# A change to a kernel

A Trainium2 kernel in Tile for eight cores. Each change is traced through the code before it is run; then its result is given, and at the end why.

## The inputs

The reference program's inputs, by name, type and shape, before any split over the cores:

~~~text
x: bfloat16 [16, 256, 32, 32]
L0_conv_gamma: bfloat16 [256]
L0_conv_beta: bfloat16 [256]
L0_conv_w_qkv: bfloat16 [768, 256]
L0_conv_b_qkv: bfloat16 [768]
L0_conv_w_proj: bfloat16 [256, 256]
L0_conv_b_proj: bfloat16 [256]
L1_conv_w1: bfloat16 [1, 2, 3, 3]
L1_conv_b1: bfloat16 [1]
L1_conv_w2: bfloat16 [1, 1, 3, 3]
L1_conv_b2: bfloat16 [1]
L2_conv_gn_w: bfloat16 [256]
L2_conv_gn_b: bfloat16 [256]
L2_conv_wq: bfloat16 [256, 256]
L2_conv_bq: bfloat16 [256]
L2_conv_wk: bfloat16 [256, 256]
L2_conv_bk: bfloat16 [256]
L2_conv_wv: bfloat16 [256, 256]
L2_conv_bv: bfloat16 [256]
L2_conv_wp: bfloat16 [256, 256]
L2_conv_bp: bfloat16 [256]
L3_conv_Wq: bfloat16 [32, 256]
L3_conv_bq: bfloat16 [32]
L3_conv_Wk: bfloat16 [32, 256]
L3_conv_bk: bfloat16 [32]
L3_conv_Wv: bfloat16 [256, 256]
L3_conv_bv: bfloat16 [256]
L3_conv_gamma: bfloat16 [1]
~~~

## The kernel

This version passes the check below.

~~~python
import numpy as np
from concourse import mybir
from concourse.libnrt import PhysicalAddress, get_dma_mask_from_physical, logical_to_physical_core_id
BF = mybir.dt.bfloat16
F32 = mybir.dt.float32
ALU = mybir.AluOpType
AF = mybir.ActivationFunctionType
AX = mybir.AxisListType
EPS = 1e-5
def input_shard_spec():
    return {"x": (("core_a", "core_b", "hbm"), None, None, None)}
class Kern:
    def __init__(self, tc, ins, outs):
        self.tc, self.nc, self.ins, self.out = tc, tc.nc, ins, outs[0]
    def load(self, cst):
        nc, ins = self.nc, self.ins
        self.xs = [cst.tile([128, 2, 1024], BF, name=f"x{b}") for b in range(2)]
        xin = ins["x"]
        def xload(b, k, eng):
            eng.dma_start(out=self.xs[b][:, k], in_=xin[b, 128 * k:128 * (k + 1)].rearrange("p h w -> p (h w)"))
        def wload(name, n, eng):
            t = cst.tile([128, n, 256], BF, name="w_" + name)
            eng.dma_start(out=t[:], in_=ins[name].rearrange("(a p) c -> p a c", p=128))
            return t
        def col(name, eng, n=2):
            t = cst.tile([128, n], BF, name="c_" + name)
            eng.dma_start(out=t[:], in_=ins[name].rearrange("(k p) -> p k", p=128))
            return t
        SP, ACT = nc.sync, nc.scalar
        xload(0, 0, SP)
        xload(0, 1, ACT)
        self.wqkv = wload("L0_conv_w_qkv", 6, SP)
        self.wproj = wload("L0_conv_w_proj", 2, ACT)
        gam0 = col("L0_conv_gamma", SP)
        bet0 = col("L0_conv_beta", ACT)
        self.bqkv = col("L0_conv_b_qkv", SP, 6)
        self.bprow = cst.tile([1, 256], BF, name="bprow")
        ACT.dma_start(out=self.bprow[:], in_=ins["L0_conv_b_proj"].rearrange("(a b) -> a b", a=1))
        rows = cst.tile([1, 32], BF, name="rows")
        SP.dma_start(out=rows[:, 0:18], in_=ins["L1_conv_w1"].rearrange("a b c d -> a (b c d)"))
        SP.dma_start(out=rows[:, 18:27], in_=ins["L1_conv_w2"].rearrange("a b c d -> a (b c d)"))
        SP.dma_start(out=rows[:, 27:28], in_=ins["L1_conv_b1"].rearrange("(a b) -> a b", a=1))
        SP.dma_start(out=rows[:, 28:29], in_=ins["L1_conv_b2"].rearrange("(a b) -> a b", a=1))
        SP.dma_start(out=rows[:, 29:30], in_=ins["L3_conv_gamma"].rearrange("(a b) -> a b", a=1))
        self.rows = rows
        self.wq2 = wload("L2_conv_wq", 2, SP)
        self.wk2 = wload("L2_conv_wk", 2, SP)
        self.wv2 = wload("L2_conv_wv", 2, SP)
        self.wp2 = wload("L2_conv_wp", 2, SP)
        xload(1, 0, SP)
        xload(1, 1, SP)
        self.wv3 = wload("L3_conv_Wv", 2, SP)
        self.wqk3 = cst.tile([32, 2, 256], BF, name="wqk3")
        SP.dma_start(out=self.wqk3[:, 0], in_=ins["L3_conv_Wq"][:, :])
        SP.dma_start(out=self.wqk3[:, 1], in_=ins["L3_conv_Wk"][:, :])
        gam2 = col("L2_conv_gn_w", SP)
        bet2 = col("L2_conv_gn_b", SP)
        self.bq2 = col("L2_conv_bq", SP)
        self.bv2 = col("L2_conv_bv", SP)
        self.bp2 = col("L2_conv_bp", SP)
        self.bv3 = col("L3_conv_bv", SP)
        self.bqk = cst.tile([32, 2], BF, name="bqk")
        SP.dma_start(out=self.bqk[:, 0:1], in_=ins["L3_conv_bq"].rearrange("(p a) -> p a", a=1))
        SP.dma_start(out=self.bqk[:, 1:2], in_=ins["L3_conv_bk"].rearrange("(p a) -> p a", a=1))
        self.gam = {0: gam0, 2: gam2}
        self.bet = {0: bet0, 2: bet2}
    def consts(self, cst, stg):
        nc = self.nc
        g = nc.gpsimd
        self.cst, self.stg = cst, stg
        self.ident = cst.tile([128, 128], BF, name="ident")
        nc.vector.memset(self.ident[:], 0.0)
        g.affine_select(out=self.ident[:], in_=self.ident[:], compare_op=ALU.not_equal, fill=1.0, base=0,
                        pattern=[[-1, 128]], channel_multiplier=1)
        self.gm = cst.tile([128, 128], F32, name="gm")
        nc.vector.memset(self.gm[:], 0.0)
        for b in range(4):
            nc.vector.memset(self.gm[32 * b:32 * b + 32, 32 * b:32 * b + 32], 1.0 / 32)
        self.mhalf = cst.tile([128, 2], F32, name="mhalf")
        g.memset(self.mhalf[:], -0.5)
        self.ones1 = cst.tile([1, 128], BF, name="ones1")
        nc.vector.memset(self.ones1[:], 1.0)
        ew = 450
        e = stg.tile([128, 3, 480], BF, name="e")
        nc.vector.memset(e[:], 0.0)
        for d in range(3):
            g.affine_select(out=e[:, d, 0:ew], in_=e[:, d, 0:ew], compare_op=ALU.not_equal, fill=1.0, base=161,
                            pattern=[[-1, ew]], channel_multiplier=1)
        ev = e[:].rearrange("p d (a b) -> p d a b", b=32)
        self.e = e
        self.warm()
        g.memset(ev[:, 0, :, 0:1], 0.0)
        g.memset(ev[:, 2, :, 1:2], 0.0)
        self.e = e
        self.vs = []
        for i in range(2):
            v = cst.tile([128, 8, 258], BF, name=f"v{i}")
            g.memset(v[:, :, 256:257], 1.0)
            self.vs.append(v)
        self.rec = cst.tile([128, 2, 3, 8], F32, name="rec")
        self.A, self.tb, self.Bm = {}, {}, {}
    def fold_a(self, wq, wk, name):
        nc = self.nc
        t = self.cst.tile([128, 2, 256], BF, name=name)
        ps = self.psg.tile([128, 512], F32, tag="G")
        for k in range(2):
            for o in range(2):
                nc.tensor.matmul(ps[:, 256 * k:256 * k + 256], lhsT=wq[:, o, 128 * k:128 * k + 128],
                                 rhs=wk[:, o, :], start=(o == 0), stop=(o == 1))
        nc.scalar.activation(t[:].rearrange("p a c -> p (a c)"), ps[:], AF.Copy)
        return t
    def fold_cols(self, w, vec, name, add=None):
        nc = self.nc
        t = self.cst.tile([128, 2], F32, name=name)
        ps = self.psc.tile([128, 512], F32, tag="C")
        for j in range(2):
            for o in range(2):
                nc.tensor.matmul(ps[:, j:j + 1], lhsT=w[:, o, 128 * j:128 * j + 128], rhs=vec[:, o:o + 1],
                                 start=(o == 0), stop=(o == 1))
        if add is None:
            nc.scalar.activation(t[:], ps[:, 0:2], AF.Copy)
        else:
            nc.vector.tensor_add(t[:], ps[:, 0:2], add[:])
        return t
    def transpose_w(self, w, name):
        nc = self.nc
        t = self.cst.tile([128, 2, 256], BF, name=name)
        ps = self.psu.tile([128, 2, 256], BF, tag="U")
        for a in range(2):
            for b in range(2):
                nc.tensor.transpose(ps[:, b, 128 * a:128 * a + 128], w[:, a, 128 * b:128 * b + 128], self.ident[:])
        nc.scalar.activation(t[:], ps[:], AF.Copy)
        return t
    def fold_b(self, wv, wpT, name):
        return self.fold_a(wv, wpT, name)
    def warm(self):
        ps = self.pss.tile([128, 1024], F32, tag="S")
        for i in range(9):
            self.nc.tensor.matmul(ps[:, 0:450], lhsT=self.e[:, 0, 0:128], rhs=self.e[:, 0, 0:450], start=True, stop=True)
    def setup0(self):
        wqkv, bqkv = self.wqkv, self.bqkv
        self.A[0] = self.fold_a(wqkv[:, 0:2], wqkv[:, 2:4], "A0")
        self.tb[0] = self.fold_cols(wqkv[:, 2:4], bqkv[:, 0:2], "tb0")
    def setup0b(self):
        nc = self.nc
        wqkv, bqkv = self.wqkv, self.bqkv
        self.wpT0 = self.transpose_w(self.wproj, "wpT0")
        self.Bm[0] = self.fold_b(wqkv[:, 4:6], self.wpT0, "Bm0")
        bvb = self.stg.tile([128, 2, 128], BF, name="bvb")
        for v in range(2):
            nc.gpsimd.tensor_copy(bvb[:, v], bqkv[:, 4 + v:5 + v].to_broadcast([128, 128]))
        ps = self.psg.tile([128, 512], F32, tag="G")
        for v in range(2):
            nc.tensor.matmul(ps[:, 0:256], lhsT=bvb[:, v], rhs=self.wpT0[:, v], start=(v == 0), stop=False)
        nc.tensor.matmul(ps[:, 0:256], lhsT=self.ones1[:], rhs=self.bprow[:], start=False, stop=True)
        self.vb0 = self.cst.tile([128, 2, 256], F32, name="vb0")
        for i in range(2):
            nc.scalar.activation(self.vb0[:, i], ps[:, 0:256], AF.Copy)
    def setup1(self):
        nc, cst = self.nc, self.cst
        ps = self.psc.tile([128, 512], F32, tag="C")
        nc.tensor.matmul(ps[:, 0:30], lhsT=self.ones1[:], rhs=self.rows[:, 0:30], start=True, stop=True)
        sc = cst.tile([128, 32], F32, name="sc")
        nc.vector.tensor_copy(sc[:, 0:30], ps[:, 0:30])
        self.b1, self.gam3 = sc[:, 27:28], sc[:, 29:30]
        self.nb2 = cst.tile([128, 1], F32, name="nb2")
        nc.vector.tensor_scalar(self.nb2[:], sc[:, 28:29], -1.0, None, ALU.mult)
        self.kt = []
        for ch in range(3):
            ps = self.psg.tile([128, 512], F32, tag="G")
            si = self.stg.tile([128, 9, 128], BF, tag="si", bufs=2)
            for t in range(9):
                dh, dw = t // 3 - 1, t % 3 - 1
                wi = 9 * ch + t
                if t % 3 != 2:
                    nc.scalar.activation(si[:, t], self.ident[:], AF.Copy, scale=sc[:, wi:wi + 1])
                else:
                    nc.vector.tensor_scalar(si[:, t], self.ident[:], sc[:, wi:wi + 1], None, ALU.mult)
            for t in range(9):
                dh, dw = t // 3 - 1, t % 3 - 1
                st = 33 + 32 * dh + dw
                nc.tensor.matmul(ps[:, 0:384], lhsT=si[:, t], rhs=self.e[:, dw + 1, st:st + 384], start=(t == 0), stop=(t == 8))
            kt = cst.tile([128, 3, 128], BF, name=f"kt{ch}")
            nc.scalar.activation(kt[:].rearrange("p a c -> p (a c)"), ps[:, 0:384], AF.Copy,
                                 scale=1.0 / 256 if ch == 0 else 1.0)
            self.kt.append(kt)
    def setup2(self):
        self.A[2] = self.fold_a(self.wq2, self.wk2, "A2")
        yield 0.5
        self.tb[2] = self.fold_cols(self.wk2, self.bq2, "tb2")
        wpT2 = self.transpose_w(self.wp2, "wpT2")
        yield 0.4
        self.Bm[2] = self.fold_b(self.wv2, wpT2, "Bm2")
        self.pb2 = self.fold_cols(wpT2, self.bv2, "pb2", add=self.bp2)
        yield 0.6
    def setup3(self):
        nc, cst = self.nc, self.cst
        self.wvT3 = self.transpose_w(self.wv3, "wvT3")
        self.wqkT = cst.tile([128, 2, 2, 4, 32], BF, name="wqkT")
        ps = self.psu.tile([128, 2, 2, 32], BF, tag="U")
        for i in range(2):
            for k in range(2):
                nc.tensor.transpose(ps[:, i, k, :], self.wqk3[:, i, 128 * k:128 * k + 128], self.ident[0:32, 0:32])
        for c in range(4):
            nc.vector.tensor_copy(self.wqkT[:, :, :, c, :], ps[:])
        rep = self.stg.tile([32, 4, 32], BF, name="rep")
        for c in range(4):
            nc.vector.tensor_copy(rep[:, c], self.ident[0:32, 0:32])
        ps = self.psc.tile([128, 512], F32, tag="C")
        nc.tensor.matmul(ps[:, 0:2], lhsT=rep[:].rearrange("p a b -> p (a b)"), rhs=self.bqk[:], start=True, stop=True)
        self.bqk3 = cst.tile([128, 2], F32, name="bqk3")
        nc.vector.tensor_copy(self.bqk3[:], ps[:, 0:2])
        self.gbv3 = cst.tile([128, 2], F32, name="gbv3")
        nc.vector.tensor_scalar(self.gbv3[:], self.bv3[:], self.gam3, None, ALU.mult)
        yield 0.5
    def group_norm(self, x, lay, pool, res, lat=(0.0, 0.0)):
        nc = self.nc
        mv = pool.tile([128, 2, 2], F32, tag="mv")
        for k in range(2):
            st = pool.tile([128, 2, 6], F32, tag="bnst", bufs=2)
            for c in range(2):
                nc.vector.bn_stats(st[:, c], x[:, k, 512 * c:512 * c + 512])
            nc.vector.bn_aggr(mv[:, k], st[:].rearrange("p a b -> p (a b)"))
            nc.vector.scalar_tensor_tensor(mv[:, k, 1:2], mv[:, k, 0:1], mv[:, k, 0:1], mv[:, k, 1:2], ALU.mult, ALU.add)
        yield lat[0]
        ps = self.psc.tile([128, 512], F32, tag="C")
        nc.tensor.matmul(ps[:, 0:4], lhsT=self.gm[:], rhs=mv[:].rearrange("p a b -> p (a b)"), start=True, stop=True)
        gs = pool.tile([128, 2, 2], F32, tag="gs")
        nc.vector.tensor_copy(gs[:].rearrange("p a b -> p (a b)"), ps[:, 0:4])
        va = pool.tile([128, 2], F32, tag="va")
        nc.vector.tensor_mul(va[:], gs[:, :, 0], gs[:, :, 0])
        nc.vector.scalar_tensor_tensor(va[:], gs[:, :, 1], EPS, va[:], ALU.add, ALU.subtract)
        nc.gpsimd.tensor_tensor(va[:], va[:], self.mhalf[:], ALU.pow)
        s = pool.tile([128, 2], F32, tag="s")
        t = pool.tile([128, 2], F32, tag="t")
        nc.vector.tensor_mul(s[:], va[:], self.gam[lay][:])
        nc.vector.tensor_mul(t[:], gs[:, :, 0], s[:])
        nc.vector.tensor_sub(t[:], self.bet[lay][:], t[:])
        h = pool.tile([128, 2, 1024], BF, tag="h")
        for nh in range(2):
            for k in range(2):
                sl = slice(512 * nh, 512 * nh + 512)
                nc.vector.tensor_scalar(h[:, k, sl], x[:, k, sl], s[:, k:k + 1], t[:, k:k + 1], ALU.mult, ALU.add)
        yield lat[1]
        res.append(h)
    def attn_scores(self, b, h, lay, pool, res):
        nc = self.nc
        A, Bm = self.A[lay], self.Bm[lay]
        T = pool.tile([128, 2, 1024], BF, tag="T")
        for nh in range(2):
            ps = self.pss.tile([128, 2, 512], F32, tag="S")
            for j in range(2):
                for k in range(2):
                    nc.tensor.matmul(ps[:, j], lhsT=A[:, k, 128 * j:128 * j + 128], rhs=h[:, k, 512 * nh:512 * nh + 512],
                                     start=(k == 0), stop=(k == 1))
                if j == 0:
                    nc.scalar.activation(T[:, j, 512 * nh:512 * nh + 512], ps[:, j], AF.Identity, bias=self.tb[lay][:, j:j + 1])
                else:
                    nc.vector.tensor_scalar(T[:, j, 512 * nh:512 * nh + 512], ps[:, j], self.tb[lay][:, j:j + 1], None, ALU.add)
                yield 0.53
        P = pool.tile([128, 8, 1024], BF, tag="P")
        V = self.vs[b]
        for m in range(8):
            ps = self.pss.tile([128, 1024], F32, tag="S")
            for k in range(2):
                w = h[:, k, 128 * m:128 * m + 128]
                for nh in range(2):
                    nc.tensor.matmul(ps[:, 512 * nh:512 * nh + 512], lhsT=w, rhs=T[:, k, 512 * nh:512 * nh + 512],
                                     start=(k == 0), stop=(k == 1))
            nc.scalar.activation(P[:, m], ps[:], AF.Exp, scale=1.0 / 16)
            if m % 2 == 1:
                pv = self.psg.tile([128, 512], F32, tag="G")
                for i in range(2):
                    for k in range(2):
                        mm = m - 1 + i
                        nc.tensor.matmul(pv[:, 256 * i:256 * i + 256], lhsT=h[:, k, 128 * mm:128 * mm + 128], rhs=Bm[:, k],
                                         start=(k == 0), stop=(k == 1))
                dst = V[:, m - 1:m + 1, 0:256]
                if lay == 0:
                    nc.vector.tensor_add(dst, pv[:].rearrange("p (a c) -> p a c", a=2), self.vb0[:])
                else:
                    nc.vector.tensor_copy(dst, pv[:].rearrange("p (a c) -> p a c", a=2))
                yield 0.55
            yield 1.05
        res += [P, V]
    def pv(self, P, V, n, r):
        nc = self.nc
        u = self.psu.tile([128, 512], F32, tag="U")
        for m in range(8):
            nc.tensor.matmul(u[:, 0:257], lhsT=P[:, m, 128 * n:128 * n + 128], rhs=V[:, m, 0:257],
                             start=(m == 0), stop=(m == 7))
        nc.vector.reciprocal(r, u[:, 256:257])
        return u
    def layer0(self, b, pool, res):
        nc = self.nc
        x = self.xs[b]
        xT = pool.tile([128, 8, 256], BF, tag="xT")
        def xt():
            for q in range(2):
                xps = self.psu.tile([128, 4, 256], BF, tag="U")
                for i in range(4):
                    for k in range(2):
                        m = 4 * q + i
                        nc.tensor.transpose(xps[:, i, 128 * k:128 * k + 128], x[:, k, 128 * m:128 * m + 128], self.ident[:])
                nc.scalar.activation(xT[:, 4 * q:4 * q + 4], xps[:], AF.Copy)
        if b == 0:
            xt()
            self.setup0()
        hs = []
        yield from self.group_norm(x, 0, pool, hs, (0.0, 0.0) if b == 0 else (3.0, 4.0))
        h, = hs
        if b:
            xt()
        else:
            self.setup0b()
        att = []
        yield from self.attn_scores(b, h, 0, pool, att)
        P, V = att
        y = pool.tile([128, 8, 256], BF, tag="y")
        ys = pool.tile([128, 8], F32, tag="ys")
        ym = pool.tile([128, 8], F32, tag="ym")
        for n in range(8):
            r = self.rec[:, b, 0, n:n + 1]
            u = self.pv(P, V, n, r)
            nc.vector.scalar_tensor_tensor(y[:, n], u[:, 0:256], r, xT[:, n], ALU.mult, ALU.add,
                                           accum_out=ys[:, n:n + 1])
            if n % 2 == 1:
                nc.vector.tensor_reduce(ym[:, n - 1:n + 1], y[:, n - 1:n + 1], AX.X, ALU.max)
            yield 1.05
        res += [y, ys, ym]
    def conv(self, ps, src, kt, start, stop):
        nc = self.nc
        for t in range(3):
            nc.tensor.matmul(ps, lhsT=kt[:, t], rhs=src[:, 2 - t:10 - t], start=(start and t == 0), stop=(stop and t == 2))
    def layer1(self, b, y, ys, ym, pool, res):
        nc = self.nc
        cin = pool.tile([128, 3, 10], BF, tag="cin")
        nc.gpsimd.memset(cin[:], 0.0)
        nc.vector.tensor_copy(cin[:, 0, 1:9], ys[:])
        nc.vector.tensor_copy(cin[:, 1, 1:9], ym[:])
        w12 = pool.tile([128, 8], F32, tag="w12")
        nc.vector.scalar_tensor_tensor(w12[:], ys[:], 1.0 / 256, ym[:], ALU.mult, ALU.add)
        yield 2.5
        ps = self.psc.tile([128, 512], F32, tag="C")
        self.conv(ps[:, 0:8], cin[:, 0], self.kt[0], True, False)
        self.conv(ps[:, 0:8], cin[:, 1], self.kt[1], False, True)
        w3 = pool.tile([128, 8], F32, tag="w3")
        nc.vector.tensor_scalar(w3[:], ps[:, 0:8], self.b1, 0.0, ALU.add, ALU.max)
        nc.vector.tensor_add(cin[:, 2, 1:9], w12[:], w3[:])
        yield 2.5
        ps = self.psc.tile([128, 512], F32, tag="C")
        self.conv(ps[:, 0:8], cin[:, 2], self.kt[2], True, True)
        w = pool.tile([128, 8], F32, tag="w")
        nc.scalar.activation(w[:], ps[:, 0:8], AF.Exp, scale=-1.0, bias=self.nb2[:])
        nc.vector.tensor_scalar(w[:], w[:], 1.0, None, ALU.add)
        nc.vector.reciprocal(w[:], w[:])
        dg = pool.tile([128, 8, 128], BF, tag="dg", bufs=1)
        for n in range(8):
            nc.vector.tensor_scalar(dg[:, n], self.ident[:], w[:, n:n + 1], None, ALU.mult)
        yield 4.0
        z = self.xs[b]
        for k in range(2):
            ps = self.pss.tile([128, 8, 128], F32, tag="S")
            for n in range(8):
                nc.tensor.matmul(ps[:, n], lhsT=y[:, n, 128 * k:128 * k + 128], rhs=dg[:, n], start=True, stop=True)
            nc.scalar.activation(z[:, k].rearrange("p (a c) -> p a c", c=128), ps[:], AF.Copy)
            yield 0.55
        res.append(z)
    def back(self, ub, n0, nt):
        ps = self.psg.tile([128, 2, 128 * nt], BF, tag="G")
        for k in range(2):
            for i in range(nt):
                self.nc.tensor.transpose(ps[:, k, 128 * i:128 * i + 128], ub[:, n0 + i, 128 * k:128 * k + 128], self.ident[:])
        return ps
    def layer2(self, b, z, pool, res, lag):
        nc = self.nc
        hs = []
        yield from self.group_norm(z, 2, pool, hs, (4.0, 5.0))
        h, = hs
        att = []
        yield from self.attn_scores(b, h, 2, pool, att)
        P, V = att
        ub = pool.tile([128, 8, 256], BF, tag="xT")
        z3 = pool.tile([128, 2, 1024], BF, tag="h")
        q4 = pool.tile([128, 1024], BF, tag="q4")
        def back(n0, nt):
            ps = self.back(ub, n0, nt)
            sl = slice(128 * n0, 128 * (n0 + nt))
            for k in range(2):
                nc.vector.scalar_tensor_tensor(z3[:, k, sl], ps[:, k], self.pb2[:, k:k + 1], z[:, k, sl], ALU.add, ALU.add)
        for n in range(8):
            r = self.rec[:, b, 1, n:n + 1]
            u = self.pv(P, V, n, r)
            nc.scalar.activation(ub[:, n], u[:, 0:256], AF.Copy, scale=r)
            yield 1.05
            if n in (3, 5):
                back(*((0, 4) if n == 3 else (4, 2)))
                yield 0.3
        yield lag
        self.query3(z3, q4, 0)
        back(6, 2)
        yield 0.3
        yield from self.values3(b, z3, 0)
        res += [z3, q4]
    def values3(self, b, z3, half):
        nc, V = self.nc, self.vs[b]
        pv = self.pss.tile([128, 4, 256], F32, tag="S")
        for i in range(4):
            m = 4 * half + i
            for k in range(2):
                nc.tensor.matmul(pv[:, i], lhsT=z3[:, k, 128 * m:128 * m + 128], rhs=self.wvT3[:, k],
                                 start=(k == 0), stop=(k == 1))
            if i % 2:
                dst = V[:, 4 * half + i - 1:4 * half + i + 1, 0:256]
                if half == 0 or i == 1:
                    nc.scalar.activation(dst, pv[:, i - 1:i + 1], AF.Copy, scale=self.gam3)
                else:
                    nc.vector.tensor_scalar(dst, pv[:, i - 1:i + 1], self.gam3, None, ALU.mult)
            yield 0.27
    def query3(self, z3, q4, nh):
        nc = self.nc
        ps = self.psg.tile([128, 512], F32, tag="G")
        for k in range(2):
            nc.tensor.matmul(ps[:], lhsT=self.wqkT[:, 0, k].rearrange("p a d -> p (a d)"),
                             rhs=z3[:, k, 512 * nh:512 * nh + 512], start=(k == 0), stop=(k == 1))
        nc.vector.tensor_scalar(q4[:, 512 * nh:512 * nh + 512], ps[:], self.bqk3[:, 0:1], None, ALU.add)
    def layer3(self, b, z3, q4, pool, tiles, done):
        nc = self.nc
        kg = pool.tile([128, 256], BF, tag="kg")
        ps = self.psc.tile([128, 512], F32, tag="C")
        for k in range(2):
            for g in range(4):
                nc.tensor.matmul(ps[32 * g:32 * g + 32, 0:256], lhsT=self.wqkT[:, 1, k, 0], rhs=z3[:, k, 256 * g:256 * g + 256],
                                 start=(k == 0), stop=(k == 1))
        nc.scalar.activation(kg[:], ps[:, 0:256], AF.Identity, bias=self.bqk3[:, 1:2])
        yield 0.3
        V = self.vs[b]
        P = pool.tile([128, 8, 1024], BF, tag="P")
        ub = pool.tile([128, 8, 256], BF, tag="xT")
        def scores(qt):
            ps = [self.pss.tile([128, 4, 256], F32, tag="S", name=f"sc{g}") for g in range(2)]
            for i in range(2):
                for g in range(4):
                    nc.tensor.matmul(ps[g // 2][:, 2 * (g % 2) + i], lhsT=kg[32 * g:32 * g + 32, 128 * i:128 * i + 128],
                                     rhs=q4[32 * g:32 * g + 32, 256 * qt:256 * qt + 256], start=True, stop=True)
            for g in range(2):
                dst = P[:, 4 * g:4 * g + 4, 256 * qt:256 * qt + 256]
                nc.scalar.activation(dst, ps[g][:], AF.Exp, scale=float(32 ** -0.5))
                nc.vector.tensor_scalar(dst, dst, float(np.exp(-10.0)), float(np.exp(10.0)), ALU.max, ALU.min)
        def finish(i):
            k0, nk, t0, w, out = tiles[i]
            ps = self.psg.tile([128, nk, w], BF, tag="G")
            for k in range(nk):
                for c in range(0, w, 128):
                    nc.tensor.transpose(ps[:, k, c:c + 128], ub[:, (t0 + c) // 128, 128 * (k0 + k):128 * (k0 + k) + 128],
                                        self.ident[:])
            for k in range(nk):
                nc.vector.scalar_tensor_tensor(out[:, 0, k], ps[:, k], self.gbv3[:, k0 + k:k0 + k + 1],
                                               z3[:, k0 + k, t0:t0 + w], ALU.add, ALU.add)
            done(i)
        scores(0)
        yield from self.values3(b, z3, 1)
        self.query3(z3, q4, 1)
        yield 0.53
        for qt in range(4):
            if qt < 3:
                scores(qt + 1)
                yield 0.5
            n0 = 2 * qt
            last = b == 1 and qt == 3
            if not last:
                for n in (n0, n0 + 1):
                    r = self.rec[:, b, 2, n:n + 1]
                    u = self.pv(P, V, n, r)
                    nc.scalar.activation(ub[:, n], u[:, 0:256], AF.Copy, scale=r)
                    yield 1.05
            else:
                us = [self.psu.tile([128, 512], F32, tag="U", name=f"ul{i}") for i in range(2)]
                for lo, hi in ((128, 257), (0, 128)):
                    for i in range(2):
                        n, u = n0 + i, us[i]
                        r = self.rec[:, b, 2, n:n + 1]
                        for m in range(8):
                            nc.tensor.matmul(u[:, lo:hi], lhsT=P[:, m, 128 * n:128 * n + 128], rhs=V[:, m, lo:hi],
                                             start=(m == 0), stop=(m == 7))
                        if lo:
                            nc.vector.reciprocal(r, u[:, 256:257])
                        nc.scalar.activation(ub[:, n, lo:lo + 128], u[:, lo:lo + 128], AF.Copy, scale=r)
                        yield 0.53
                    if lo:
                        finish(len(tiles) - 2)
            for i, (k0, nk, t0, w, out) in enumerate(tiles):
                if t0 + w == 256 * qt + 256 and not (last and k0):
                    finish(i)
                    yield 0.3
    def gather(self, cc, b, piece, sem):
        nc, tc = self.nc, self.tc
        k0, nk, t0, w, tile = piece
        dst = self.out.rearrange("(r b) (k p) h w -> b p r k (h w)", b=2, p=128)[b][:, :, k0:k0 + nk, t0:t0 + w]
        for arm in tc.SwitchCoreId([mybir.EngineType.Pool, mybir.EngineType.SP], n=128):
            rank = arm.logical % 8
            root = logical_to_physical_core_id(arm.logical - rank, arm.node_id_4, trn_type="TRN2")
            pa = PhysicalAddress.from_phys(root)
            if rank:
                mask = get_dma_mask_from_physical(arm.pa.phys, root)
                cc.remote_dma(tile[:, rank], tile[:, 0], remote_sem=sem, pid=pa.pnc, routing_id=pa.rid, dma_engine_mask=mask)
                continue
            senders = [logical_to_physical_core_id(arm.logical + r, arm.node_id_4, trn_type="TRN2") for r in range(1, 8)]
            total = sum(get_dma_mask_from_physical(p, root).bit_count() for p in senders)
            cc.wait_entry_barrier(synchronizes=[tile[:, 1]])
            cc.wait_inc(sem, total, acquire=[tile[:, r] for r in range(1, 8)])
            for k in range(nk):
                nc.sync.dma_start(out=dst[:, :, k], in_=tile[:, :, k])
class ImagePool:
    def __init__(self, pool, b):
        self.pool, self.b = pool, b
    def tile(self, shape, dtype, tag, bufs=1, name=None):
        return self.pool.tile(shape, dtype, tag=f"{tag}_{self.b}", name=f"{tag}_{self.b}", bufs=bufs)
def interleave(gens):
    live = [[c, g] for c, g in gens]
    while live:
        live.sort(key=lambda e: e[0])
        try:
            live[0][0] += next(live[0][1])
        except StopIteration:
            live.pop(0)
def kernel(tc, ins, outs):
    nc = tc.nc
    kn = Kern(tc, ins, outs)
    with (
        tc.sbuf_pool(name="cst", bufs=1) as cst,
        tc.sbuf_pool(name="stg", bufs=1) as stg,
        tc.sbuf_pool(name="work", bufs=1) as work,
        tc.psum_pool(name="pss", bufs=2) as pss,
        tc.psum_pool(name="psu", bufs=2) as psu,
        tc.psum_pool(name="psg", bufs=1) as psg,
        tc.psum_pool(name="psc", bufs=1) as psc,
    ):
        kn.pss, kn.psu, kn.psg, kn.psc = pss, psu, psg, psc
        kn.load(cst)
        kn.consts(cst, stg)
        pieces = [
            [(0, 2, 512 * i, 512) for i in range(2)],
            [(0, 2, 256 * i, 256) for i in range(3)] + [(1, 1, 768, 256), (0, 1, 768, 256)],
        ]
        tiles = []
        for b in range(2):
            ts = []
            for i, (k0, nk, t0, w) in enumerate(pieces[b]):
                t = cst.tile([128, 8, nk, w], BF, name=f"all{b}{i}")
                ts.append((k0, nk, t0, w, t[:]))
            tiles.append(ts)
        every = [t[-1] for ts in tiles for t in ts]
        with tc.collective(replica_groups=[list(range(8))], shared_outs=every, sems=len(every)) as cc:
            def image(b):
                pool = ImagePool(work, b)
                r0, r1, r2 = [], [], []
                yield from kn.layer0(b, pool, r0)
                if b == 0:
                    kn.setup1()
                yield from kn.layer1(b, *r0, pool, r1)
                if b == 0:
                    yield from kn.setup2()
                    yield from kn.setup3()
                yield from kn.layer2(b, r1[0], pool, r2, 8.0 if b == 0 else 0.0)
                def done(i):
                    kn.gather(cc, b, tiles[b][i], cc.sems[len(pieces[0]) * b + i])
                yield from kn.layer3(b, *r2, pool, tiles[b], done)
            interleave([(0.0, image(0)), (18.0, image(1))])
~~~

## The check

Each version is built for the chip and then run in the instruction-level simulator with its race detector on. The run must end, and the outputs must be finite and agree with the reference within bounds. A version can fail by a data race, a semaphore race, a deadlock, NaN or inf, wrong values, a read of memory that it has not written, or a refusal by the build. The simulator fills memory that was never written with NaN and refuses most reads of bytes that still belong to an earlier tile. Tile gives a tile its slot at its first write; tiles of one tag take their slots in the order in which the code first writes them, while other ready work may be reordered; a deadlock over slots is found when the kernel is built.

## Change 1, to the kernel above

~~~diff
--- before.py
+++ after.py
@@ -72,6 +72,11 @@
         nc.vector.memset(self.ident[:], 0.0)
         g.affine_select(out=self.ident[:], in_=self.ident[:], compare_op=ALU.not_equal, fill=1.0, base=0,
                         pattern=[[-1, 128]], channel_multiplier=1)
+        wm = stg.tile([128, 512], BF, name="wm")
+        nc.vector.memset(wm[:], 0.0)
+        ps = self.pss.tile([128, 1024], F32, tag="S")
+        for i in range(8):
+            nc.tensor.matmul(ps[:, 0:512], lhsT=wm[:, 0:128], rhs=wm[:], start=True, stop=True)
         self.gm = cst.tile([128, 128], F32, name="gm")
         nc.vector.memset(self.gm[:], 0.0)
         for b in range(4):
@@ -80,18 +85,12 @@
         g.memset(self.mhalf[:], -0.5)
         self.ones1 = cst.tile([1, 128], BF, name="ones1")
         nc.vector.memset(self.ones1[:], 1.0)
-        ew = 450
-        e = stg.tile([128, 3, 480], BF, name="e")
-        nc.vector.memset(e[:], 0.0)
-        for d in range(3):
-            g.affine_select(out=e[:, d, 0:ew], in_=e[:, d, 0:ew], compare_op=ALU.not_equal, fill=1.0, base=161,
-                            pattern=[[-1, ew]], channel_multiplier=1)
-        ev = e[:].rearrange("p d (a b) -> p d a b", b=32)
-        self.e = e
-        self.warm()
-        g.memset(ev[:, 0, :, 0:1], 0.0)
-        g.memset(ev[:, 2, :, 1:2], 0.0)
-        self.e = e
+        self.rep = cst.tile([32, 4, 34], BF, name="rep")
+        g.memset(self.rep[:], 0.0)
+        for r in range(4):
+            g.tensor_copy(self.rep[:, r, 1:33], self.ident[0:32, 0:32])
+        self.kt = cst.tile([128, 3, 3, 128], BF, name="kt")
+        g.memset(self.kt[:], 0.0)
         self.vs = []
         for i in range(2):
             v = cst.tile([128, 8, 258], BF, name=f"v{i}")
@@ -112,7 +111,7 @@
     def fold_cols(self, w, vec, name, add=None):
         nc = self.nc
         t = self.cst.tile([128, 2], F32, name=name)
-        ps = self.psc.tile([128, 512], F32, tag="C")
+        ps = self.psu.tile([128, 512], F32, tag="U")
         for j in range(2):
             for o in range(2):
                 nc.tensor.matmul(ps[:, j:j + 1], lhsT=w[:, o, 128 * j:128 * j + 128], rhs=vec[:, o:o + 1],
@@ -133,10 +132,6 @@
         return t
     def fold_b(self, wv, wpT, name):
         return self.fold_a(wv, wpT, name)
-    def warm(self):
-        ps = self.pss.tile([128, 1024], F32, tag="S")
-        for i in range(9):
-            self.nc.tensor.matmul(ps[:, 0:450], lhsT=self.e[:, 0, 0:128], rhs=self.e[:, 0, 0:450], start=True, stop=True)
     def setup0(self):
         wqkv, bqkv = self.wqkv, self.bqkv
         self.A[0] = self.fold_a(wqkv[:, 0:2], wqkv[:, 2:4], "A0")
@@ -165,25 +160,25 @@
         self.b1, self.gam3 = sc[:, 27:28], sc[:, 29:30]
         self.nb2 = cst.tile([128, 1], F32, name="nb2")
         nc.vector.tensor_scalar(self.nb2[:], sc[:, 28:29], -1.0, None, ALU.mult)
-        self.kt = []
-        for ch in range(3):
-            ps = self.psg.tile([128, 512], F32, tag="G")
-            si = self.stg.tile([128, 9, 128], BF, tag="si", bufs=2)
-            for t in range(9):
-                dh, dw = t // 3 - 1, t % 3 - 1
-                wi = 9 * ch + t
-                if t % 3 != 2:
-                    nc.scalar.activation(si[:, t], self.ident[:], AF.Copy, scale=sc[:, wi:wi + 1])
+        nc.vector.tensor_scalar(sc[:, 0:9], sc[:, 0:9], 1.0 / 256, None, ALU.mult)
+        idw = self.stg.tile([32, 3, 9, 32], BF, name="idw")
+        for d in range(3):
+            nc.vector.tensor_tensor(idw[:, d], self.ident[0:32, 0:32].unsqueeze(1).to_broadcast([32, 9, 32]),
+                                    sc[0:32, 0:27].rearrange("p (a d) -> p d a", d=3)[:, d].unsqueeze(2).to_broadcast([32, 9, 32]),
+                                    ALU.mult)
+        ps = self.psg.tile([128, 3, 3, 32], F32, tag="G", name="bands")
+        for d in range(3):
+            nc.tensor.matmul(ps[:].rearrange("p a b c -> p (a b c)"), lhsT=self.rep[:, :, 2 - d:34 - d],
+                             rhs=idw[:, d].rearrange("p a b -> p (a b)"), start=(d == 0), stop=(d == 2))
+        for dh in range(3):
+            for r in range(4):
+                row = r + 4 - (dh - 1)
+                t, r2 = 2 - row // 4, row % 4
+                dst = self.kt[32 * r:32 * r + 32, :, t, 32 * r2:32 * r2 + 32]
+                if r % 2:
+                    nc.vector.tensor_copy(dst, ps[32 * r:32 * r + 32, :, dh])
                 else:
-                    nc.vector.tensor_scalar(si[:, t], self.ident[:], sc[:, wi:wi + 1], None, ALU.mult)
-            for t in range(9):
-                dh, dw = t // 3 - 1, t % 3 - 1
-                st = 33 + 32 * dh + dw
-                nc.tensor.matmul(ps[:, 0:384], lhsT=si[:, t], rhs=self.e[:, dw + 1, st:st + 384], start=(t == 0), stop=(t == 8))
-            kt = cst.tile([128, 3, 128], BF, name=f"kt{ch}")
-            nc.scalar.activation(kt[:].rearrange("p a c -> p (a c)"), ps[:, 0:384], AF.Copy,
-                                 scale=1.0 / 256 if ch == 0 else 1.0)
-            self.kt.append(kt)
+                    nc.scalar.activation(dst, ps[32 * r:32 * r + 32, :, dh], AF.Copy)
     def setup2(self):
         self.A[2] = self.fold_a(self.wq2, self.wk2, "A2")
         yield 0.5
@@ -203,11 +198,8 @@
                 nc.tensor.transpose(ps[:, i, k, :], self.wqk3[:, i, 128 * k:128 * k + 128], self.ident[0:32, 0:32])
         for c in range(4):
             nc.vector.tensor_copy(self.wqkT[:, :, :, c, :], ps[:])
-        rep = self.stg.tile([32, 4, 32], BF, name="rep")
-        for c in range(4):
-            nc.vector.tensor_copy(rep[:, c], self.ident[0:32, 0:32])
         ps = self.psc.tile([128, 512], F32, tag="C")
-        nc.tensor.matmul(ps[:, 0:2], lhsT=rep[:].rearrange("p a b -> p (a b)"), rhs=self.bqk[:], start=True, stop=True)
+        nc.tensor.matmul(ps[:, 0:2], lhsT=self.rep[:, :, 1:33], rhs=self.bqk[:], start=True, stop=True)
         self.bqk3 = cst.tile([128, 2], F32, name="bqk3")
         nc.vector.tensor_copy(self.bqk3[:], ps[:, 0:2])
         self.gbv3 = cst.tile([128, 2], F32, name="gbv3")
@@ -342,14 +334,14 @@
         nc.vector.scalar_tensor_tensor(w12[:], ys[:], 1.0 / 256, ym[:], ALU.mult, ALU.add)
         yield 2.5
         ps = self.psc.tile([128, 512], F32, tag="C")
-        self.conv(ps[:, 0:8], cin[:, 0], self.kt[0], True, False)
-        self.conv(ps[:, 0:8], cin[:, 1], self.kt[1], False, True)
+        self.conv(ps[:, 0:8], cin[:, 0], self.kt[:, 0], True, False)
+        self.conv(ps[:, 0:8], cin[:, 1], self.kt[:, 1], False, True)
         w3 = pool.tile([128, 8], F32, tag="w3")
         nc.vector.tensor_scalar(w3[:], ps[:, 0:8], self.b1, 0.0, ALU.add, ALU.max)
         nc.vector.tensor_add(cin[:, 2, 1:9], w12[:], w3[:])
         yield 2.5
         ps = self.psc.tile([128, 512], F32, tag="C")
-        self.conv(ps[:, 0:8], cin[:, 2], self.kt[2], True, True)
+        self.conv(ps[:, 0:8], cin[:, 2], self.kt[:, 2], True, True)
         w = pool.tile([128, 8], F32, tag="w")
         nc.scalar.activation(w[:], ps[:, 0:8], AF.Exp, scale=-1.0, bias=self.nb2[:])
         nc.vector.tensor_scalar(w[:], w[:], 1.0, None, ALU.add)
~~~

### Trace

1. The diff, hunk by hunk.
- `consts`, first hunk: adds `wm` [128,512] BF in `stg`, eight matmuls into an S tile of `pss`.
- `consts`, second hunk: drops `e`, `ev` and the `warm` call. Adds `self.rep` [32,4,34] and `self.kt` [128,3,3,128] in `cst`.
- `fold_cols`: its PSUM tile moves from `psc` tag C to `psu` tag U.
- `warm` is removed.
- `setup1`: the `si`/`e` product is replaced by `idw` [32,3,9,32], a "bands" tile of tag G, and twelve block copies into `self.kt`.
- `setup3`: local `rep` is replaced by `self.rep[:, :, 1:33]`.
- `layer1`: `self.kt[0]` becomes `self.kt[:, 0]`, and so on. `conv` itself is in no hunk.

2. Warm-up. `nc.vector.memset(wm[:], 0.0)` covers all of `wm` before the matmuls read it. Each output is 512 fp32 = 2048 bytes, one bank. The S tile is written and never read, so its slot is released after the last matmul. No other use of `self.e` or `warm` remains: the former readers were `warm` and the old `setup1`, both gone.

3. `rep`. `g.memset(self.rep[:], 0.0)` writes all 34 columns; four `g.tensor_copy` calls put the 32x32 identity in columns 1 to 32. Is there a stale read between Q7 cores? The Trainium skill warns that a Pool instruction can read what a different core wrote just before. Here memset and copies touch partitions 0 to 31 in place, each core on its own 16, and `ident` is read on the same partitions that `affine_select` wrote. The dependency is also one Tile tracks. Closed.

4. `fold_cols` under tag U, `bufs=2`. In `setup0` it follows two `xt` tiles, each evacuated by one ACT copy. In `setup2` it neighbours `transpose_w` and, for image 1, `xt`. Every `pv` tile has its evacuation issued before the generator yields, so no U tile is held open across another's first write there. The `us` pair of the last block comes long after. The [128,512] F32 tile is one bank, like the others. No cycle in slots appears.

5. `setup1`, scalars. `sc[:, 0:9]` is multiplied by 1/256 in place; `sc[:, 27:30]`, used for `b1`, `nb2` and `gam3`, is untouched. The scale is a power of two, so rounding to BF is unchanged against the old late scale. Both SBUF inputs of the `tensor_tensor` start at partition 0, the same quadrant. Views: `"p (a d) -> p d a"` with d=3 gives [32,3,9]; `[:, d]` gives [32,9], broadcast to [32,9,32]. Here `a` = 3*ch + dh and `d` = dw. Shapes agree.

6. Bands matmul. lhsT is `rep[:, :, 2 - d:34 - d]`, 32 partitions by 4x32 = 128 columns; rhs is [32,288]; output 288*4 = 1152 bytes, inside one bank. Slices: d=0 gives 2:34, d=1 gives 1:33, d=2 gives 0:32, all inside 34. Element (q; r,c) is 1 where 2-d+c-1 = q, so q = c+1-d. Hence band[(r,c), a, c2] holds the weight where c2 = c-(d-1). With source column = output column + dw, this is right, and the padding columns drop off-edge pixels. Start on d=0 and stop on d=2 form one accumulation group.

7. Block copies, legality. Sources and destinations start at partitions 0, 32, 64, 96 and have shape [32,3,32]. PSUM is read by ACT and DVE only; Tile orders same-bank accesses. `g.memset(self.kt[:], 0.0)` fills the unwritten blocks, so no byte is unwritten at the first `conv`.

8. Block copies, indices. Question: does `t = 2 - row // 4` fit what `conv` expects? First the old meaning. `e` is 1 at i = 161 + p. The old read starts at 33+32*dh+dw, so column j of the product is set where j = 128 + p - 32*dh - dw. With `(a c)` split, t = j // 128. In rows, for source row r within its block, j // 32 is r + 4 - dh, apart from the column shift that the masks confine. So old t = row // 4.

9. Cross-check with the unchanged `conv`: `rhs=src[:, 2 - t:10 - t]`. `cin` holds block s at index s+1, so output block n reads source block n+1-t. For t=2 the source is block n-1; for t=0 it is block n+1.

10. Now the new loop by hand.
- dh=0 (true offset -1), r=0: row = 0+4+1 = 5, t = 2-1 = 1, r2 = 1. Source row 0 feeds output row 1 of the same block: right.
- dh=0, r=3: row = 8, t = 2-2 = 0, r2 = 0. Source row 3 feeds row 0 of the next block, so the source must be block n-1, which is t=2. The code stores into t=0, where `conv` supplies block n+1.
- dh=1, any r: row = r+4, t=1, r2=r: right.
- dh=2, r=0: row = 3, t = 2-0 = 2, r2 = 3. Source row 0 feeds row 3 of the preceding block, so t=0 is needed; the code stores into t=2, where block n-1 is read.
- dh=2, r=3: row = 6, t=1, r2=2: right.

11. Does anything downstream reverse it? `layer1` passes `self.kt[:, 0]`, whose axis 1 is t, to `conv`, which uses `kt[:, t]` with `2 - t`. No reversal. So t=0 and t=2 are exchanged for every channel of both convolutions.

12. Size of the effect. Output rows 0 and 3 of each four-row block, half of the image, take one row of taps from a wrong block, 8 rows away. At the borders, image row 0 should see zero above; it gets row 7 of the image (block 1, row 3). Image row 31 likewise gets block 6, row 0 (row 24) instead of zero. Rows 4 to 27 at block edges get an unrelated row. The `ym` channel is a maximum over 256 channels, well away from zero, so border errors are not small relative to the taps. The sum goes through `Exp` into `w`, scales `y`, and `z` carries it on the residual path to the output. All values stay finite.

13. `setup3`: `self.rep[:, :, 1:33]` is the identity repeated four times, as the old `rep` was; 128 stationary columns on 32 partitions. Sound. Space shrinks: `e` (2880 bytes), two `si` slots (4608), the three old `kt` tiles (2304) and the old `rep` (256) go, while `wm`, `kt`, `rep` and `idw` add 1024+2304+272+1728.

14. Forecast. No order, slot, legality or unwritten-byte fault is found. The exchanged block index is certain on every schedule and should give finite, wrong gate values. What could let it pass is only small convolution weights beneath the check's bounds, which are not printed.

Verdict before the run: it gives wrong values (chance of passing: 7 in 100).

### Result

The version was refused by the build.

~~~text
AssertionError: matmul: the stationary operand (lhsT) lowers to [[136, 32], [34, 4], [1, 32]], which must be a [K, M] pattern with exactly one free dimension (got 3 dims including the partition dim); slice or rearrange lhsT so its free dims merge (the compiler back end: "RHS AP can only have one free dimension")
~~~

## Trying a fix

The message refuses a stationary operand with two free dimensions. In `[[136, 32], [34, 4], [1, 32]]`, 136 is the row of `self.rep`, 4 times 34. The slice `self.rep[:, :, 2 - d:34 - d]` takes 32 of every 34 columns, so its four groups cannot merge. The tile line `[32, 4, 34]` set this off, and `self.rep[:, :, 1:33]` in `setup3` has the same slip. A repair can supply 128 adjacent columns for each shift. Three ready-shifted copies, built once in `consts`, serve both places. Element `(q; r, c)` must be 1 where `q = c + 1 - d`. The refusal also hid the exchanged block index found in step 10: `conv` wants source block n-1 at t=2, hence `t = row // 4`.

~~~diff
--- before.py
+++ after.py
@@ -86,8 +86,10 @@
         self.ones1 = cst.tile([1, 128], BF, name="ones1")
         nc.vector.memset(self.ones1[:], 1.0)
-        self.rep = cst.tile([32, 4, 34], BF, name="rep")
+        self.rep = cst.tile([32, 3, 4, 32], BF, name="rep")
         g.memset(self.rep[:], 0.0)
         for r in range(4):
-            g.tensor_copy(self.rep[:, r, 1:33], self.ident[0:32, 0:32])
+            g.tensor_copy(self.rep[:, 0, r, 0:31], self.ident[0:32, 1:32])
+            g.tensor_copy(self.rep[:, 1, r], self.ident[0:32, 0:32])
+            g.tensor_copy(self.rep[:, 2, r, 1:32], self.ident[0:32, 0:31])
         self.kt = cst.tile([128, 3, 3, 128], BF, name="kt")
         g.memset(self.kt[:], 0.0)
@@ -169,10 +171,10 @@
         ps = self.psg.tile([128, 3, 3, 32], F32, tag="G", name="bands")
         for d in range(3):
-            nc.tensor.matmul(ps[:].rearrange("p a b c -> p (a b c)"), lhsT=self.rep[:, :, 2 - d:34 - d],
+            nc.tensor.matmul(ps[:].rearrange("p a b c -> p (a b c)"), lhsT=self.rep[:, d].rearrange("p a b -> p (a b)"),
                              rhs=idw[:, d].rearrange("p a b -> p (a b)"), start=(d == 0), stop=(d == 2))
         for dh in range(3):
             for r in range(4):
                 row = r + 4 - (dh - 1)
-                t, r2 = 2 - row // 4, row % 4
+                t, r2 = row // 4, row % 4
                 dst = self.kt[32 * r:32 * r + 32, :, t, 32 * r2:32 * r2 + 32]
                 if r % 2:
@@ -200,5 +202,5 @@
             nc.vector.tensor_copy(self.wqkT[:, :, :, c, :], ps[:])
         ps = self.psc.tile([128, 512], F32, tag="C")
-        nc.tensor.matmul(ps[:, 0:2], lhsT=self.rep[:, :, 1:33], rhs=self.bqk[:], start=True, stop=True)
+        nc.tensor.matmul(ps[:, 0:2], lhsT=self.rep[:, 1].rearrange("p a b -> p (a b)"), rhs=self.bqk[:], start=True, stop=True)
         self.bqk3 = cst.tile([128, 2], F32, name="bqk3")
         nc.vector.tensor_copy(self.bqk3[:], ps[:, 0:2])
~~~

Each `self.rep[:, d]` is 128 adjacent columns, so it lowers to one free dimension in both matmuls. The zeroed column 31 of shift 0 and column 0 of shift 2 drop the pixels off the edge. With `t = row // 4`, row 8 goes to t=2 and row 3 to t=0, as `conv` reads them. `rep` grows from 272 to 768 bytes, less than the removed `e` and `si` freed. The remaining risk is a build rule on a later new line, or a slot cycle through the moved `fold_cols` tile; neither is visible. Chance of passing: 88 in 100.

The patched version passed the check.

The run confirms that the patched version builds and stays within the check's bounds; it was not run on a chip. The patch cures both faults, the refused operand and the exchanged block index, though no run tested either hunk alone. It gives up 496 bytes per partition for `self.rep` and eight more `g.tensor_copy` calls than the change had (twelve against four), and adds no ordering beyond them. The slices could instead be copied dense just before each matmul. Adjacent columns meet the message's rule but are not the only pattern that does: 128 columns at one even step also form a single free dimension.

## Why change 1 failed

The rule comes from the build: in a matmul without a DoubleRow `perf_mode`, as here, the free dims of a stationary operand must merge into one, so each outer step must equal the extent of the run inside it. Before the change, `rep` was a dense [32, 4, 32] tile and `si[:, t]` a plain run of 128, so both operands met it.

The second fault breaks a rule of the kernel's own: the block index t in `self.kt` must match `2 - t` in `conv`. The old product with `e` gave t as j // 128, which kept that match.

On a chip. The build refuses this version, so no program exists and nothing reaches a chip.

The trace in hindsight. Step 6 went wrong. It quoted `rep[:, :, 2 - d:34 - d]`, counted "4x32 = 128 columns" and checked that the slices stay inside 34, but took a product of two dims for one dimension. Step 13 repeated this for `self.rep[:, :, 1:33]`, calling it "Sound". The removed code was a hint: `lhsT=rep[:].rearrange("p a b -> p (a b)")` flattened its tile, and the new line dropped that. Step 14's claim that no legality fault was found rests on this.

Step 12's row numbers hold: output row 3 takes row 0 of block n-1, 7 rows up where the right source is 1 down, so "8 rows away" is the distance between the wrong and right sources.

Steps 8 to 11 found the second fault, the exchange of t=0 and t=2. The refusal came before any value was computed, and the patched version uses `row // 4`, so no run shows the effect of the exchange alone (not run).

To carry over. When a change feeds a sliced tile to a matmul as lhsT, write out its step and count pairs: a slice of a dense tile that trims an inner dimension but leaves it more than one index, while it keeps several indices of an outer one, leaves the free dims unmergeable, and the build here accepts exactly one.
